# A change to a kernel

A Trainium2 kernel in raw Bass. Each change is traced through the code before it is run; then its result is given, and at the end why.

## The inputs

The reference program's inputs, by name, type and shape:

~~~text
L0_attn_x: float32 [16, 256, 128]
L0_attn_ln_g: float32 [128]
L0_attn_ln_b: float32 [128]
L0_attn_w_qkv: float32 [1024, 128]
L0_attn_w_out: float32 [128, 512]
L0_ffn_router_w: float32 [128, 8]
L0_ffn_router_b: float32 [8]
L0_ffn_sw1: float32 [128, 256]
L0_ffn_sb1: float32 [256]
L0_ffn_sw2: float32 [256, 128]
L0_ffn_sb2: float32 [128]
L0_ffn_rw1: float32 [8, 128, 256]
L0_ffn_rb1: float32 [8, 256]
L0_ffn_rw2: float32 [8, 256, 128]
L0_ffn_rb2: float32 [8, 128]
L1_attn_ln_w: float32 [128]
L1_attn_ln_b: float32 [128]
L1_attn_uv_w: float32 [640, 128]
L1_attn_uv_b: float32 [640]
L1_attn_gamma: float32 [2, 128]
L1_attn_beta: float32 [2, 128]
L1_attn_w: float32 [127]
L1_attn_o_w: float32 [128, 256]
L1_attn_o_b: float32 [128]
L1_ffn_gate_w: float32 [32, 128]
L1_ffn_gate_bias: float32 [32]
L1_ffn_expert_gate: float32 [32, 64, 128]
L1_ffn_expert_up: float32 [32, 64, 128]
L1_ffn_expert_down: float32 [32, 128, 64]
L1_ffn_shared_gate: float32 [128, 128]
L1_ffn_shared_up: float32 [128, 128]
L1_ffn_shared_down: float32 [128, 128]
~~~

## The kernel

This version passes the check below. Parts that the changes do not touch are left out, as marked.

~~~python
from contextlib import ExitStack
import numpy as np
import concourse.bass as bass
from concourse import mybir
F32 = mybir.dt.float32
F32R = mybir.dt.float32r
BF16 = mybir.dt.bfloat16
ALU = mybir.AluOpType
ACT = mybir.ActivationFunctionType
AX_X = mybir.AxisListType.X
P = 128
SEQS, SEQ, D = 16, 256, 128
G = 2
TOK = G * SEQ
TILES = TOK // P
STEPS = SEQS // G
LAST = STEPS - 1
HEADS, DH, WINDOW = 8, 64, 128
# ... lines 19 to 22 left out
CH1 = E1 * HID1 // P
GROUPS = 4
GE = 256
RING = 4
# ... lines 27 to 31 left out
C_LN0G, C_LN0B, C_B1, C_UVB, C_GAMMA, C_BETA, C_OB, C_LN1G, C_LN1B, C_B2 = 0, 1, 2, 20, 23, 25, 27, 28, 29, 30
COLS = 39
# ... lines 34 to 41 left out
    def at(self, s, i=None):
        done = s * self.per_step + (self.per_step if i is None else i + 1)
        return self.sem, done * self.unit
# ... lines 45 to 52 left out
class Waits:
    def __init__(self, engine):
        self.engine, self.met = engine, {}
    def wait_ge(self, sem, value):
        if value > self.met.get(sem, 0):
            self.met[sem] = value
            self.engine.wait_ge(sem, value)
def two_layers(nc, A, out):
    pe, act, dve, pool, sp = nc.tensor, nc.scalar, nc.vector, nc.gpsimd, nc.sync
    with ExitStack() as ctx:
# ... lines 63 to 66 left out
        def event(name, per_step=1, unit=1):
            return Event(semaphore(name), per_step, unit)
# ... lines 69 to 73 left out
        xin = sb("xin", [P, 2, TILES, D])
        cols = weight("cols", [P, COLS])
        wide = sb("wide", [P, PAIRS, TOK])
        wqk_whole, wv_whole = wide[:, 0, :], wide[:, 1, :]
        uvw_whole = wide[:, 2:4, :].rearrange("p a t -> p (a t)")[:, 0:5 * P]
        for name, whole in (("wqk", wqk_whole), ("wv", wv_whole), ("uvw", uvw_whole)):
# ... lines 80 to 84 left out
        wb = sb("wb", [P, 2 * RING, TOK])
# ... lines 86 to 89 left out
        wo0 = weight("wo0", [P, 4, D])
        w2 = weight("w2", [P, E0 + 1, 2, D])
# ... lines 92 to 94 left out
        wo1 = weight("wo1", [P, 2, D])
        sd = weight("sd", [P, P])
        ed = weight("ed", [P, CH1, D])
# ... lines 98 to 104 left out
        eg = sb("eg", [P, 2, CH1, P], F32R)
        eu = sb("eu", [P, 2, CH1, P], F32R)
        ident = sb("ident", [P, P])
# ... lines 108 to 110 left out
        x1 = sb("x1", [P, TILES, D])
        x1s = sb("x1s", [P, TILES, D])
        y1r = sb("y1r", [P, TILES, D])
        y0r = sb("y0r", [P, TILES, D])
# ... lines 115 to 119 left out
        yc = [sb("yc0", [P, 2, TOK], F32R), sb("yc1", [P, 2, TOK], F32R)]
        zc = sb("zc", [P, 2, TOK], F32R)
# ... lines 122 to 128 left out
        wt0 = sb("wt0", [E0, TOK])
        qka = sb("qka", [P, 2, TOK])
        qks = sb("qks", [P, 2, TOK])
        rtmp = sb("rtmp", [P, 2, TOK])
        qr = sb("qr", [P, PAIRS, TOK])
        kr = sb("kr", [P, PAIRS, TOK])
# ... lines 135 to 141 left out
        atc = sb("atc", [P, 4, TOK])
        hid = pw[:, :, :, :].rearrange("p r (a b) k -> p (r a) (b k)", b=2)
        z0r = y1r
        lay = pt[:, 1, 4:8, :].rearrange("p a q -> p (a q)")
        wden = pt[0:HEADS, 0, 4:8, :].rearrange("p a q -> p (a q)")
        acc0 = lay
        out0 = [[(y0r if s else x1s)[:, :, :].rearrange("p t d -> p (t d)"),
                 pt[:, 0, 4:8, :].rearrange("p a q -> p (a q)")] for s in range(STEPS)]
        def rows_of(ap):
            return ap.rearrange("p (t d) -> p t d", d=D)
        z1r = orow = rows_of(wide[:, 3, :])
# ... lines 153 to 165 left out
        wt1 = sb("wt1", [E1, TOK])
# ... lines 167 to 173 left out
        gu = sb("gu", [P, 2, TOK])
# ... lines 175 to 177 left out
        hh = [atc[:, n, :] for n in range(3)] + [
            pt[:, n // 2, 4 * (n % 2):4 * (n % 2) + 4, :].rearrange("p a q -> p (a q)") for n in range(3)]
        ps = ctx.enter_context(nc.psum_tensor("ps", [P, 8, 512], F32))
        scratch0 = nc.dram_tensor("scratch0", (E0, TOK), F32).ap()
        scratch2 = nc.dram_tensor("scratch2", (HEADS, TOK), F32).ap()
        scratch1 = nc.dram_tensor("scratch1", (E1, TOK), F32).ap()
        def bank(k):
            return ps[:, k, :]
# ... lines 186 to 190 left out
        ACC = 7
# ... lines 192 to 200 left out
        def columns1(s):
            return yc[1 if s == LAST else 0]
        LOADED = {n: semaphore("w_" + n) for n in weights}
        X = [event("x_even", 1, 16), event("x_odd", 1, 16)]
        OUT = event("out", 1, 16)
        SCRATCH0, SCRATCH1, SCRATCH2 = (event(n, 1, 16) for n in ("scratch0", "scratch1", "scratch2"))
        DEN_WIDE = event("den_wide", 2, 16)
        WB = [semaphore(f"wb{k}") for k in range(RING)]
        STAGED = [semaphore(f"staged{k}") for k in range(2)]
        CONSTANTS, IDENT, SHORT_IDENT = event("constants"), event("ident"), event("short_ident")
        VARIANCE, RSTD = [event("variance0"), event("variance1")], [event("rstd0"), event("rstd1")]
        SHIFT = [event("shift0"), event("shift1")]
        Y0_ROWS, Z0_ROWS, Y1_ROWS, Z1_ROWS = (event(n) for n in ("y0_rows", "z0_rows", "y1_rows", "z1_rows"))
        Y0_TURNED, Z0_TURNED, Y1_TURNED, Z1_TURNED = (event(n) for n in (
            "y0_turned", "z0_turned", "y1_turned", "z1_turned"))
        Y0_HIGH, Y0_LOW, Y1_COLS, Y1_HIGH, Y1_LOW = (event(n) for n in (
            "y0_high", "y0_low", "y1_cols", "y1_high", "y1_low"))
        Z0_HIGH, Z0_COLS, Z0_LOW, Z1_HIGH, Z1_COLS, Z1_LOW = (event(n) for n in (
            "z0_high", "z0_cols", "z0_low", "z1_high", "z1_cols", "z1_low"))
        WQK_SPLIT, WV_SPLIT, UVW_SPLIT = event("wqk_split"), event("wv_split"), event("uvw_split")
        PROJECTED, SWAPPED, STRAIGHT, TURNED_K, TURNED_Q, ROPED_K, ROPED = (event(n, PAIRS) for n in (
            "projected", "swapped", "straight", "turned_k", "turned_q", "roped_k", "roped"))
        VALUES, VALUE_ROWS = event("values", TILES), event("value_rows", TILES)
        SCORES, MAXIMA, INVERTED, WEIGHED = (event(n, UNITS) for n in (
            "scores", "maxima", "inverted", "weighed"))
        OUT_COLS = event("out_cols", PAIRS)
        EXPS, TRANSPOSED, PT = (event(n, 2 * UNITS) for n in ("exps", "transposed", "pt"))
        DEN_TURNED, DEN_COPIED, NORMALISED = event("den_turned"), event("den_copied"), event("normalised", PAIRS)
        LOGITS0, LOGITS0_ROWS, LOGITS0_LESS, EXP0, WEIGHTS0, WEIGHTS0_TURNED, WT0 = (event(n) for n in (
            "logits0", "logits0_rows", "logits0_less", "exp0", "weights0", "weights0_turned", "wt0"))
        UP0, GELU, DOWN0 = (event(n, 2 * (E0 + 1)) for n in ("up0", "gelu", "down0"))
        WEIGHTED0, ADDED0 = event("weighted0", E0), event("added0", E0 - 2)
        ATTENTION_OUT, JOINED0 = event("attention_out"), event("joined0")
        LAY0, ROWS0, X1, X1S = event("lay0"), event("rows0"), event("x1"), event("x1s")
        LOGITS1, TANH1, WEIGHTS1, WEIGHTS1_TURNED, WT1 = (
            event(n) for n in ("logits1", "tanh1", "weights1", "weights1_turned", "wt1"))
        UV, UV_SILU, AFFINE, SWAPPED1, TURNED1, ROPED1 = (event(n, k) for n, k in (
            ("uv", 3), ("uv_silu", 3), ("affine", 2), ("swapped1", 2), ("turned1", 2), ("roped1", 2)))
        V1, V1_BIASED, V1_SILU, QK1, KERNEL1, KV1, GATED = (event(n, 2) for n in (
            "v1", "v1_biased", "v1_silu", "qk1", "kernel1", "kv1", "gated"))
# ... lines 241 to 246 stand in the diff
        def wb_layer0(k, s):
            return WB[k], 16 * (s + 1) + 64 * max(0, s - 1)
        def wb_layer1(n, s):
            return WB[n % RING], 16 * min(s + 2, STEPS) + 64 * s + 32 * (n // RING + 1)
        def hh_event(s, c):
            if c < 0:
                return HH_WEIGHED.at(s, 0)
            return HH_POOL.at(s, c) if c < CH1 - 2 else HH_DVE.at(s, c - (CH1 - 2))
# ... lines 255 to 260 left out
        first_loads = ["cols", "wqk", "wv", "rope0", "rw0", "gw", "w1"]
        load_order = first_loads + [n for n in weights if n not in first_loads]
        def load(engine, name):
            t, src = weights[name]
            engine.dma_start(t[tuple(slice(None) for _ in t.shape)], src).then_inc(LOADED[name], 16)
        staged = [("sgu", 0)] + [(n, c) for n in ("eg", "eu") for c in range(0, CH1, 4)]
        SPLIT_RW0, SPLIT_W1, SPLIT_STAGED = 0, 1, 4
        def staging(n):
            name, c = staged[n]
            chunks = 2 if name == "sgu" else 4
            half = gu[:, n % 2, :].rearrange("p (c k) -> p c k", k=P)[:, 0:chunks, :]
            src = A["sgu"] if name == "sgu" else A[name][:, c:c + 4, :]
# ... lines 273 to 278 stand in the diff
            for n, name in enumerate(load_order):
                if n % 2 == 0:
                    load(sp, name)
            sp.dma_start(xin[:, 1, :, :], A["x"][1]).then_inc(*X[1].one)
            def stage(n):
                if n >= 2:
                    w.wait_ge(*LOW.at(0, SPLIT_STAGED + n - 2))
                half, src, _ = staging(n)
                sp.dma_start(half, src).then_inc(STAGED[n % 2], 16)
            def weights_layer0_out(s):
# ... lines 289 to 292 left out
                for k in range(RING):
                    w.wait_ge(*(wb_layer0(k, 0) if s == 1 else wb_layer1(RING + k, s - 2)) if s else (WB[k], 0))
                if s:
                    by_token = bass.AP(tensor=scratch0.tensor, offset=0, ap=[[1, P], [P, E0 * TILES]])
                    with nc.allow_non_contiguous_dma(reason="a weight of 4 bytes goes to each row"):
                        sp.dma_start(by_token, wr0[:, :, :].rearrange("p e t -> p (e t)")).then_inc(*SCRATCH0.one)
                else:
                    sp.dma_start(scratch0, wt0[:, :]).then_inc(*SCRATCH0.one)
            def weights_layer0(s):
# ... lines 302 to 304 left out
                for k in range(RING):
                    if s == 1:
                        w.wait_ge(*WEIGHTED0.at(0, 2 * k + 1))
                    elif s:
                        w.wait_ge(*HH_WEIGHED.at(s - 2, 1 + 2 * (RING + k) + 1))
                    src = bass.AP(tensor=scratch0.tensor, offset=2 * k * TOK,
                                  ap=[[0, P], [TOK, 2], [1, TOK]])
                    sp.dma_start(wb[:, 2 * k:2 * k + 2, :], src).then_inc(WB[k], 16)
            def weights_layer1(s, n):
                k = n % RING
                if n == 0:
                    w.wait_ge(*WT1.at(s))
                    sp.dma_start(scratch1, wt1[:, :]).then_inc(*SCRATCH1.one)
                w.wait_ge(*SCRATCH1.at(s))
                if n >= RING:
                    w.wait_ge(*HH_WEIGHED.at(s, 1 + 2 * (n - RING) + 1))
                elif s < LAST:
                    w.wait_ge(*WEIGHTED0.at(s + 1, 2 * k + 1))
                else:
                    w.wait_ge(*HH_WEIGHED.at(s - 1, 1 + 2 * (RING + k) + 1))
                for par in range(2):
                    src = bass.AP(tensor=scratch1.tensor, offset=(4 * n + par) * TOK,
                                  ap=[[0, 64], [2 * TOK, 2], [1, TOK]])
                    sp.dma_start(wb[64 * par:64 * par + 64, 2 * k:2 * k + 2, :], src).then_inc(WB[k], 16)
            def denominators(s):
                w.wait_ge(*DEN_COPIED.at(s))
                w.wait_ge(*DEN_WIDE.at(s - 1))
                sp.dma_start(scratch2, wden).then_inc(*SCRATCH2.one)
# ... lines 333 to 340 left out
                w.wait_ge(*OUT.at(s - 2))
                for par in range(2):
                    src = bass.AP(tensor=scratch2.tensor, offset=par * TOK,
                                  ap=[[0, 64], [2 * TOK, PAIRS], [1, TOK]])
                    sp.dma_start(wide[64 * par:64 * par + 64, :, :], src).then_inc(*DEN_WIDE.one)
            def output(s):
                w.wait_ge(*OUT_ROWS.at(s))
                sp.dma_start(out[s], orow[:, :, :]).then_inc(*OUT.one)
            for s in range(STEPS):
# ... lines 350 to 359 left out
                if s > 1:
                    output(s - 2)
# ... lines 362 to 364 left out
                    stage(6)
                denominators(s)
                if s:
                    for n in range(RING):
                        weights_layer1(s - 1, n)
                if s + 2 < STEPS:
                    w.wait_ge(*X1.at(s))
                    sp.dma_start(xin[:, s % 2, :, :], A["x"][s + 2]).then_inc(*X[s % 2].one)
# ... lines 373 to 383 stand in the diff
            def take(k):
                if k in freed:
                    w.wait_ge(*freed[k])
            def turn_rows(src, k, done, emptied):
                take(k)
                for t in range(TILES):
                    m = pe.transpose(bank(k)[:, t * P:(t + 1) * P], src[:, t, :], ident[:, :])
                m.then_inc(*done.one)
# ... lines 392 to 408 left out
            def project(s, p, k):
                w.wait_ge(*WQK_SPLIT.at(0))
                w.wait_ge(*Z0_HIGH.at(s))
                take(k)
# ... lines 413 to 418 left out
            def values(s, t, k):
                w.wait_ge(*WV_SPLIT.at(0))
                take(k)
# ... lines 422 to 426 left out
            def scores(s, u):
                p, g = u // G, u % G
                banks = [score_bank(u, par) for par in range(2)]
                for b in banks:
                    take(b)
                    pe.matmul(ps[:, b, P:3 * P], short_ident[:, :],
                              mask[:, :, :].rearrange("p q k -> p (q k)"), start=True, stop=False,
                              skip_group_check=True)
                w.wait_ge(*ROPED_K.at(s, p))
                w.wait_ge(*ROPED.at(s, p))
                for qt in range(2):
                    for par, b in enumerate(banks):
                        rows = slice(64 * par, 64 * par + 64)
                        q0 = g * SEQ + qt * P
                        m = pe.matmul(ps[:, b, qt * SEQ:(qt + 1) * SEQ], qr[rows, p, q0:q0 + P],
                                      kr[rows, p, g * SEQ:(g + 1) * SEQ], start=False, stop=True,
                                      skip_group_check=True)
                m.then_inc(*SCORES.one)
                for par, b in enumerate(banks):
                    freed[b] = EXPS.at(s, 2 * u + par)
            def turn(s, u, par):
                k = TURN_BANKS[par]
                w.wait_ge(*EXPS.at(s, 2 * u + par))
                take(k)
                for j in range(4):
                    kt, qt = j // 2, j % 2
                    m = pe.transpose(bank(k)[:, j * P:(j + 1) * P],
                                     pw[:, u % 2, 2 * par + qt, kt * P:(kt + 1) * P], ident[:, :])
                m.then_inc(*TRANSPOSED.one)
                freed[k] = PT.at(s, 2 * u + par)
            def weigh(s, u):
# ... lines 458 to 460 left out
                if g == 0:
                    take(b)
# ... lines 463 to 473 left out
            def turn_denominators(s, k):
                w.wait_ge(*INVERTED.at(s))
                take(k)
                for t in range(TILES):
                    m = pe.transpose(bank(k)[0:HEADS, t * P:(t + 1) * P], rden[:, t, :], ident[:, :])
                m.then_inc(*DEN_TURNED.one)
                freed[k] = DEN_COPIED.at(s)
            def logits0(s, k):
                w.wait_ge(*Y0_LOW.at(s))
                w.wait_ge(*LOW.at(0, SPLIT_RW0))
                take(k)
                for t in range(TILES):
                    c, rows = 2 * E0 * t, slice(t * P, (t + 1) * P)
                    pe.matmul(bank(k)[:, c:c + 2 * E0], columns0(s)[:, 0, rows],
                              rw0[:, :, :].rearrange("p a e -> p (a e)"), start=True, stop=False,
                              skip_group_check=True)
                    m = pe.matmul(bank(k)[:, c:c + E0], columns0(s)[:, 1, rows], rw0[:, 0, :],
                                  start=False, stop=True, skip_group_check=True)
                m.then_inc(*LOGITS0.one)
                freed[k] = LOGITS0_ROWS.at(s)
            def turn_weights0(s, k):
                w.wait_ge(*WEIGHTS0.at(s))
                take(k)
                for t in range(TILES):
                    m = pe.transpose(bank(k)[0:E0, t * P:(t + 1) * P], wr0[:, :, t], ident[:, :])
# ... lines 499 to 503 left out
            def up0_half(s, e, c):
# ... lines 505 to 508 left out
                take(k)
# ... lines 510 to 512 left out
            def down0(s, e):
                w.wait_ge(LOADED["w2"], 16)
                k = ACC if e == E0 else DOWNS0[e % 2]
                for c in range(2):
                    n = 2 * place0(e) + c
                    w.wait_ge(*GELU.at(s, n))
                    if c == 0:
                        take(k)
# ... lines 521 to 523 left out
            def attention_out(s):
                w.wait_ge(LOADED["wo0"], 16)
                w.wait_ge(*NORMALISED.at(s))
                for c in range(4):
                    m = pe.matmul(bank(ACC), wo0[:, c, :], atc[:, c, :], start=False, stop=c == 3)
                m.then_inc(*ATTENTION_OUT.one)
            def rows0(s, k):
                w.wait_ge(*LAY0.at(s))
                take(k)
                for t in range(TILES):
                    m = pe.transpose(bank(k)[:, t * P:(t + 1) * P], lay[:, t * P:(t + 1) * P], ident[:, :])
                m.then_inc(*ROWS0.one)
                freed[k] = X1.at(s)
            def rows1(s, k):
                w.wait_ge(*LAY1.at(s))
                take(k)
                for t in range(TILES):
# ... lines 541 to 546 stand in the diff
                take(k)
                for t in range(TILES):
                    m = pe.matmul(bank(k)[:, t * E1:(t + 1) * E1], y1f[s][:, t * P:(t + 1) * P], gw[:, :],
                                  start=True, stop=True)
                m.then_inc(*LOGITS1.one)
                freed[k] = TANH1.at(s)
            def turn_weights1(s, k):
                w.wait_ge(*WEIGHTS1.at(s))
                take(k)
                for t in range(TILES):
                    m = pe.transpose(bank(k)[0:E1, t * P:(t + 1) * P], wr1[:, t, :], ident[:, :])
                m.then_inc(*WEIGHTS1_TURNED.one)
                freed[k] = WT1.at(s)
            def uv(s, c, i, k):
                w.wait_ge(*UVW_SPLIT.at(0))
                w.wait_ge(*Z1_LOW.at(s))
                take(k)
# ... lines 564 to 568 left out
            def v1(s, h, k):
                take(k)
                for t in range(2):
                    tt = 2 * h + t
                    half, rows = bank(k)[:, t * GE:(t + 1) * GE], slice(tt * P, (tt + 1) * P)
                    pe.matmul(half, zc[:, 0, rows], uvw[:, 0, 3 * P:5 * P], start=True, stop=False)
                    pe.matmul(half, zc[:, 0, rows], uvw[:, 1, 3 * P:5 * P], start=False, stop=False)
                    m = pe.matmul(half, zc[:, 1, rows], uvw[:, 0, 3 * P:5 * P], start=False, stop=True)
                m.then_inc(*V1.one)
                freed[k] = V1_BIASED.at(s, h)
            def qk1(s, g, k):
                w.wait_ge(*ROPED1.at(s, 1))
                take(k)
# ... lines 582 to 587 left out
            def kv1(s, g, k):
                w.wait_ge(*KERNEL1.at(s, g))
                w.wait_ge(*V1_SILU.at(s, 1))
                take(k)
# ... lines 592 to 598 left out
            def up1(s, c):
# ... lines 600 to 602 left out
                gate, upw = [[sgu[:, part, n, :] if c < 0 else m[:, part, c, :] for part in range(2)]
                             for n, m in enumerate((eg, eu))]
                take(bg)
                long_product(bg, *gate, columns1(s)).then_inc(*GATE.one)
                freed[bg] = SILU.at(s, c + 1)
                take(bu)
                long_product(bu, *upw, columns1(s)).then_inc(*UP.one)
                freed[bu] = HH_WEIGHED.at(s, c + 1)
            def down1(s, c):
                w.wait_ge(LOADED["ed"], 16)
                w.wait_ge(LOADED["sd"], 16)
# ... lines 614 to 619 stand in the diff
            def gated_out(s):
                w.wait_ge(LOADED["wo1"], 16)
                w.wait_ge(*GATED.at(s, 1))
                for ec in range(2):
                    m = pe.matmul(bank(ACC), wo1[:, ec, :], gu[:, ec, :], start=False, stop=False)
                m.then_inc(*GATED_OUT.one)
            def attention(s):
                first, second = s == 0, s == 1
# ... lines 628 to 631 left out
                for u in range(UNITS):
# ... lines 633 to 644 left out
                    if u == 0 and s > 1:
                        rows1(s - 2, 1)
# ... lines 647 to 675 left out
            def experts0(s):
                x, n, more = s - 1, s + 1, s < LAST
# ... lines 678 to 687 left out
                if s > 1:
                    turn_weights1(x, 6)
# ... lines 690 to 721 left out
            def experts0_and_chain1(s):
# ... lines 723 to 754 left out
                turn_weights1(x, 3)
                down0(s, 7)
            def experts1(s):
                x, n, more = s - 1, s + 1, s < LAST
# ... lines 759 to 791 left out
                    up1(x, c + 3)
                qk1(s, 0, 6)
                qk1(s, 1, 2)
                for c in range(8, 10):
                    down1(x, c)
                    up1(x, c + 3)
                kv1(s, 0, 3)
                kv1(s, 1, 6)
# ... lines 800 to 818 stand in the diff
            turn_y0(0, 7)
            project(0, 0, 2)
            project(0, 1, 3)
            project(0, 2, 0)
            project(0, 3, 1)
            for t, k in enumerate((4, 5, 4, 5)):
                values(0, t, k)
            for s in range(STEPS):
                attention(s)
                if s == 1:
                    experts0_and_chain1(s)
                else:
                    experts0(s)
# ... lines 832 to 837 stand in the diff
            gated_out(LAST)
            up1(LAST, 2)
            for c in range(CH1):
# ... lines 841 to 847 stand in the diff
                if n % 2:
                    load(act, name)
            def copy(dst, src, done):
                act.activation(dst, src, ACT.Copy).then_inc(*done.one)
            def affine_cols(k, g, b, high, done):
                w.wait_ge(LOADED["cols"], 16)
                for dst, e in ((zc[:, 0, :], high), (bank(k), done)):
                    act.activation(dst, bank(k), ACT.Identity, bias=cols[:, b:b + 1],
                                   scale=cols[:, g:g + 1]).then_inc(*e.one)
# ... lines 857 to 864 left out
            def y1_high(s):
                w.wait_ge(*Y1_COLS.at(s))
                if s < LAST:
# ... lines 868 to 879 left out
            def exps(s, u, par):
# ... lines 881 to 886 left out
                for qt in range(2):
                    j = 2 * par + qt
                    m = act.activation(
                        pw[:, u % 2, j, :], ps[:, score_bank(u, par), qt * SEQ:(qt + 1) * SEQ], ACT.Exp,
                        bias=nmax[:, u % 3, j:j + 1], scale=1.0, accum_out=den[:, u % 3, j:j + 1])
# ... lines 892 to 913 left out
            def gelu_half(s, e, c):
# ... lines 915 to 920 left out
                act.activation(hid[:, n % 4, :], bank(UPS0[n % 2]), ACT.Gelu,
                               bias=cols[:, C_B1 + 2 * e + c:C_B1 + 2 * e + c + 1],
                               scale=1.0).then_inc(*GELU.one)
            def lay1(s):
                w.wait_ge(*DOWN.at(s))
                act.activation(lay[:, :], bank(ACC), ACT.Identity, bias=cols[:, C_OB:C_OB + 1],
                               scale=1.0).then_inc(*LAY1.one)
            def normalise(layer, twice, s, dst, src, done):
                w.wait_ge(*SHIFT[layer].at(s))
                for t in range(TILES):
                    m = act.activation(dst[:, t, :], src[:, t, :], ACT.Identity,
                                       bias=shift[:, layer, twice, t:t + 1],
                                       scale=rstd[:, layer, twice, t:t + 1])
# ... lines 934 to 938 left out
            def z0_rows(s):
                w.wait_ge(*X1S.at(s - 2))
# ... lines 941 to 946 left out
            def tanh1(s, k):
                w.wait_ge(*LOGITS1.at(s))
                act.activation(er1[:, :], bank(k)[:, 0:TILES * E1], ACT.Tanh, scale=0.5).then_inc(*TANH1.one)
# ... lines 950 to 953 left out
            def uv_silu(s, c, i, dst, k):
# ... lines 955 to 959 left out
                act.activation(dst, bank(k), ACT.Silu, bias=cols[:, C_UVB + c:C_UVB + c + 1],
                               scale=1.0).then_inc(*UV_SILU.one)
            def affine1(s):
# ... lines 963 to 967 left out
                for i in range(2):
                    act.activation(affine(s, i), bs[:, :], ACT.Identity, bias=cols[:, C_BETA + i:C_BETA + i + 1],
                                   scale=cols[:, C_GAMMA + i:C_GAMMA + i + 1]).then_inc(*AFFINE.one)
# ... lines 971 to 973 left out
            def silu(s, c):
                w.wait_ge(*GATE.at(s, c + 1))
                if c >= 2:
                    w.wait_ge(*hh_event(s, c - 3))
                else:
                    if s < LAST:
                        w.wait_ge(*NORMALISED.at(s + 1))
                    if s:
                        w.wait_ge(*hh_event(s - 1, (14, 15, 13)[c + 1]))
                act.activation(sgl[:, (c + 1) % 3, :], bank(UPS1[2 * ((c + 1) % 2)]), ACT.Silu).then_inc(*SILU.one)
# ... lines 984 to 1031 left out
            def experts0(s):
                x, n, more = s - 1, s + 1, s < LAST
# ... lines 1034 to 1077 left out
            def experts1(s):
                x, n, more = s - 1, s + 1, s < LAST
                silu(x, -1)
                silu(x, 0)
                if more:
                    y0_rows(n)
                silu(x, 1)
                if more:
                    y0_high(n, 3)
                silu(x, 2)
                z1_rows(s)
                silu(x, 3)
                z1_cols(s, 6)
                silu(x, 4)
                y1_rows(s)
                silu(x, 5)
# ... lines 1094 to 1096 left out
                silu(x, 6)
                uv_silu(s, 0, 1, ut[s][0], 2)
                uv_silu(s, 1, 2, ut[s][1], 3)
                silu(x, 7)
                tanh1(s, 2)
                silu(x, 8)
                v1_silu(s, 0)
                silu(x, 9)
                v1_silu(s, 1)
                if not more:
# ... lines 1107 to 1115 stand in the diff
                    exps(n, 0, 0)
                    exps(n, 0, 1)
                lay1(x)
            w.wait_ge(*IDENT.at(0))
            act.activation(short_ident[:, :], ident[:, :], ACT.Identity).then_inc(*SHORT_IDENT.one)
            z0_rows(0)
            y0_rows(0)
            z0_cols(0, 6)
            y0_high(0, 7)
            for t, k in enumerate((4, 5, 4, 5)):
                value_rows(0, t, k)
            for s in range(STEPS):
                attention(s)
                if s == 1:
                    experts0_and_chain1(s)
                else:
                    experts0(s)
                if s:
# ... lines 1134 to 1140 stand in the diff
                instruction.then_inc(*DVE_OWN.one())
                w.wait_ge(*DVE_OWN.last())
            def variance(layer, src):
                for t in range(TILES):
                    m = dve.bn_stats(stats[:, layer, t, :], src[:, t, :])
                own(m)
                for t in range(TILES):
                    m = dve.bn_aggr(mv[:, layer, t, :], stats[:, layer, t, :])
                own(m)
                dve.tensor_scalar(ve[:, layer, 0, :], mv[:, layer, :, 1], EPS, None, ALU.add)
                dve.tensor_scalar(ve[:, layer, 1, :], mv[:, layer, :, 1], 1.0 + EPS, EPS * EPS,
                                  ALU.mult, ALU.add).then_inc(*VARIANCE[layer].one)
# ... lines 1153 to 1168 left out
            def z0_low(s, k):
                w.wait_ge(*Z0_COLS.at(s))
                dve.tensor_tensor(zc[:, 1, :], bank(k), zc[:, 0, :].bitcast(F32), ALU.subtract).then_inc(*Z0_LOW.one)
# ... lines 1172 to 1193 left out
            def rope_out(s, p, k):
                h = p % 2
                w.wait_ge(*STRAIGHT.at(s, p))
                if s != 2:
                    w.wait_ge(*TURNED_K.at(s, p))
                    dve.tensor_tensor(kr[:, p, :], kr[:, p, :], rtmp[:, h, :], ALU.add).then_inc(*ROPED_K.one)
                w.wait_ge(*TURNED_Q.at(s, p))
                dve.tensor_tensor(qr[:, p, :], bank(k) if s else qka[:, h, :], qr[:, p, :],
                                  ALU.add).then_inc(*ROPED.one)
# ... lines 1203 to 1231 left out
            def rank(gt, eq, rk, value, n):
# ... lines 1233 to 1238 left out
                own(dve.tensor_tensor(gt[:, :, :, :], gt[:, :, :, :], eq[:, :, :, :], ALU.add))
                own(dve.tensor_reduce(rk[:, :], gt[:, :, :, :].rearrange("p t e f -> p (t e) f"),
                                      AX_X, ALU.add))
            def route0_logits(s, k):
# ... lines 1243 to 1245 left out
                own(dve.tensor_tensor(lg0[:, :, :], parts[:, :, 0, :], spread(rb0[:, :], [(0, TILES), (1, E0)]),
                                      ALU.add))
                dve.tensor_tensor(lg0[:, :, :], parts[:, :, 1, :], lg0[:, :, :], ALU.add).then_inc(*LOGITS0_ROWS.one)
# ... lines 1249 to 1260 left out
            def route0_weights(s):
                w.wait_ge(*EXP0.at(s))
                w.wait_ge(*SCRATCH0.at(s - 1))
                own(dve.tensor_reduce(sm0[:, :], pr0[:, :, :], AX_X, ALU.add))
# ... lines 1265 to 1270 left out
            def weigh0(s, e):
                w.wait_ge(LOADED["cols"], 16)
# ... lines 1273 to 1282 left out
                dve.scalar_tensor_tensor(
                    out=out0[s][e % 2] if e else acc0, in0=bank(DOWNS0[e % 2]), scalar=cols[:, C_B2 + e:C_B2 + e + 1],
                    in1=wb[:, e, :], op0=ALU.add, op1=ALU.mult).then_inc(*WEIGHTED0.one)
            def join0(s):
                w.wait_ge(*ATTENTION_OUT.at(s))
                w.wait_ge(*ADDED0.at(s))
                dve.scalar_tensor_tensor(
                    out=acc0, in0=bank(ACC), scalar=cols[:, C_B2 + E0:C_B2 + E0 + 1], in1=acc0,
                    op0=ALU.add, op1=ALU.add).then_inc(*JOINED0.one)
            def lay0(s):
                w.wait_ge(*JOINED0.at(s))
                w.wait_ge(*WEIGHTED0.at(s))
                dve.tensor_tensor(lay[:, :], acc0, out0[s][(E0 - 1) % 2], ALU.add).then_inc(*LAY0.one)
            def x1_rows(s, k):
                w.wait_ge(*ROWS0.at(s))
                w.wait_ge(*X1S.at(s - 1))
                dve.tensor_tensor(x1[:, :, :], xin[:, s % 2, :, :], bank(k).rearrange("p (t d) -> p t d", d=D),
                                  ALU.add).then_inc(*X1.one)
            def out_rows(s, k):
                w.wait_ge(*ROWS1.at(s))
                w.wait_ge(*X1S.at(s))
                w.wait_ge(*OUT.at(s - 1))
                w.wait_ge(*GATED.at(min(s + 1, LAST)))
                dve.tensor_tensor(orow[:, :, :], x1s[:, :, :], bank(k).rearrange("p (t d) -> p t d", d=D),
                                  ALU.add).then_inc(*OUT_ROWS.one)
            flat = ch1[:, :, :].rearrange("p t (g e) -> p (t g) e", g=GROUPS)
            def route1_scores(s):
                w.wait_ge(LOADED["gb"], 16)
                w.wait_ge(*TANH1.at(s))
                own(dve.tensor_scalar(sc1[:, :, :].rearrange("p t e -> p (t e)"), er1[:, :], 0.5, 0.5,
                                      ALU.mult, ALU.add))
                own(dve.tensor_tensor(ch1[:, :, :], sc1[:, :, :], spread(gb[:, :], [(0, TILES), (1, E1)]),
                                      ALU.add))
            def route1_groups(s):
# ... lines 1317 to 1319 left out
                own(dve.tensor_tensor(gs1[:, :, :].rearrange("p t g -> p (t g)"),
                                      top[:, :, 0], top[:, :, 1], ALU.add))
            def route1_mask(s):
# ... lines 1323 to 1327 left out
                own(dve.tensor_scalar(mk1[:, :, :], mk1[:, :, :], 0.0, None, ALU.add))
# ... lines 1329 to 1335 left out
            def route1_weights(s):
                own(dve.tensor_tensor(mr1[:, :, :], mr1[:, :, :], mk1[:, :, :], ALU.not_equal))
                own(dve.tensor_tensor(mr1[:, :, :], mr1[:, :, :], sc1[:, :, :], ALU.mult))
                own(dve.tensor_reduce(sm1[:, :], mr1[:, :, :], AX_X, ALU.add))
                own(dve.tensor_scalar(sm1[:, :], sm1[:, :], 1e-20, None, ALU.add))
# ... lines 1341 to 1348 left out
            def v1_bias(s, h, k):
                w.wait_ge(LOADED["vb"], 16)
                w.wait_ge(*V1.at(s, h))
                w.wait_ge(*ROPED_K.at(min(s + 1, LAST)))
                dve.tensor_tensor(vrow[h][:, :, :], bank(k).rearrange("p (t e) -> p t e", e=GE),
                                  spread(vb[:, :], [(0, 2), (1, GE)]), ALU.add).then_inc(*V1_BIASED.one)
            def rope1_add(s, i):
# ... lines 1356 to 1358 left out
                dve.tensor_tensor(qa1[:, i, :], affine(s, i), qs1[:, i, :], ALU.add).then_inc(*ROPED1.one)
# ... lines 1360 to 1362 left out
            def kernel1(s, g, k):
                w.wait_ge(LOADED["relb"], 16)
                w.wait_ge(*QK1.at(s, g))
                own(dve.scalar_tensor_tensor(
                    out=kk[s][:, g, :, :], in0=bank(k).rearrange("p (j i) -> p j i", i=SEQ),
                    scalar=float(D) ** -0.5, in1=flipped, op0=ALU.mult, op1=ALU.add))
# ... lines 1369 to 1382 left out
            def weighted(s, c):
                h, k = (c + 1) % len(hh), UPS1[2 * ((c + 1) % 2) + 1]
                w.wait_ge(*UP.at(s, c + 1))
                if c < 0:
                    w.wait_ge(*DOWN.at(s - 1))
                    w.wait_ge(*SILU.at(s, 0))
                    dve.tensor_tensor(hh[h], bank(k), sgl[:, 0, :], ALU.mult).then_inc(*HH_WEIGHED.one)
                    return
                if c >= 5:
                    w.wait_ge(*DOWN.at(s, c - 5))
                w.wait_ge(*wb_layer1(c // 2, s))
                dve.tensor_tensor(hh[h], bank(k), wb[:, c % (2 * RING), :], ALU.mult).then_inc(*HH_WEIGHED.one)
                if c >= CH1 - 2:
                    w.wait_ge(*SILU.at(s, c + 1))
                    w.wait_ge(*HH_WEIGHED.at(s, c + 1))
                    dve.tensor_tensor(hh[h], hh[h], sgl[:, (c + 1) % 3, :], ALU.mult).then_inc(*HH_DVE.one)
            def split_high(high, whole):
                dve.tensor_copy(high, whole).then_inc(*HIGH.one)
            def attention(s):
# ... lines 1402 to 1408 left out
                for u in range(UNITS):
# ... lines 1410 to 1415 left out
                    if u == 1 and s > 1:
                        out_rows(s - 2, 1)
# ... lines 1418 to 1442 left out
            def experts0(s):
                x, n, first, more = s - 1, s + 1, s == 0, s < LAST
# ... lines 1445 to 1448 left out
                if more:
                    z0_low(n, 3)
# ... lines 1451 to 1483 left out
            def experts0_and_chain1(s):
# ... lines 1485 to 1489 left out
                rope1_add(x, 1)
                weigh0(s, 0)
                kernel1(x, 0, 6)
                kernel1(x, 1, 2)
                weigh0(s, 1)
                y1_low(x)
                route1_scores(x)
                weigh0(s, 2)
# ... lines 1498 to 1505 stand in the diff
                weigh0(s, 4)
                rope_in(n, 1, 2)
                rope_out(n, 0, 6)
                route1_weights(x)
                rope_out(n, 1, 2)
                weigh0(s, 5)
                rope_in(n, 2, 6)
                weigh0(s, 6)
# ... lines 1514 to 1519 left out
            def experts1(s):
                x, n, more = s - 1, s + 1, s < LAST
                weighted(x, -1)
                x1_rows(s, 6)
                weighted(x, 0)
                variance1(s)
                weighted(x, 1)
                if more:
                    y0_low(n, 3)
                weighted(x, 2)
                shifts(1, s)
                weighted(x, 3)
                z1_low(s, 6)
                weighted(x, 4)
# ... lines 1534 to 1537 left out
                weighted(x, 5)
                weighted(x, 6)
# ... lines 1540 to 1543 left out
                weighted(x, 7)
                v1_bias(s, 0, 6)
                rope1_add(s, 0)
                weighted(x, 8)
                v1_bias(s, 1, 3)
                rope1_add(s, 1)
                weighted(x, 9)
                route1_scores(s)
                weighted(x, 10)
# ... lines 1553 to 1555 left out
                weighted(x, 11)
# ... lines 1557 to 1561 left out
                weighted(x, 12)
# ... lines 1563 to 1566 left out
                weighted(x, 13)
                if not more:
                    route1_weights(s)
                weighted(x, 14)
                if more:
                    maxima(n, 0)
                weighted(x, 15)
# ... lines 1574 to 1581 left out
            z0_low(0, 6)
# ... lines 1583 to 1586 left out
            dve.wait_ge(LOADED["rw0"], 16)
            split_high(rw0[:, 0, :], rw0_whole[:, :])
            rope_in(0, 2, 0)
            for s in range(STEPS):
                attention(s)
                if s == 1:
                    experts0_and_chain1(s)
                else:
# ... lines 1595 to 1604 stand in the diff
                instruction.then_inc(*POOL_OWN.one())
                w.wait_ge(*POOL_OWN.last())
            def constants():
                own(pool.memset(ident[:, :], 0.0))
                pool.affine_select(out=ident[:, :], in_=ident[:, :], compare_op=ALU.not_equal, fill=1.0,
                                   base=0, pattern=[[-1, P]], channel_multiplier=1).then_inc(*IDENT.one)
                pool.memset(half_power[:, :, :], -0.5)
                own(pool.memset(mask[:, :, :], 0.0))
                for qt, sign in enumerate((1, -1)):
# ... lines 1614 to 1634 left out
            def add0(s, e):
# ... lines 1636 to 1638 left out
                pool.tensor_tensor(acc0, acc0, out0[s][e % 2], ALU.add).then_inc(*ADDED0.one)
            def gate_hidden(s, c):
                h = (c + 1) % len(hh)
                w.wait_ge(*HH_WEIGHED.at(s, c + 1))
                w.wait_ge(*SILU.at(s, c + 1))
                pool.tensor_tensor(hh[h], hh[h], sgl[:, (c + 1) % 3, :], ALU.mult).then_inc(*HH_POOL.one)
# ... lines 1645 to 1649 left out
            def shortcut(s):
                w.wait_ge(*Y1_ROWS.at(s))
                w.wait_ge(*OUT_ROWS.at(s - 1))
                pool.tensor_tensor(x1s[:, :, :], x1[:, :, :], y1r[:, :, :], ALU.add).then_inc(*X1S.one)
            def rope_add_k(s, p):
# ... lines 1655 to 1657 left out
                pool.tensor_tensor(kr[:, p, :], kr[:, p, :], rtmp[:, p % 2, :], ALU.add).then_inc(*ROPED_K.one)
            def rope_add_q(s, p):
                w.wait_ge(*ROPED.at(s, p - 1))
                w.wait_ge(*TURNED_Q.at(s, p))
                pool.tensor_tensor(qr[:, p, :], qr[:, p, :], qka[:, p % 2, :], ALU.add).then_inc(*ROPED.one)
# ... lines 1663 to 1677 left out
            def split_w1(i):
                w.wait_ge(LOADED["w1"], 16)
                rows = slice(3 * i, 3 * i + 3)
                split(w1[:, 0, rows, :], w1[:, 1, rows, :], w1_whole[:, rows, :])
            def split_staged(n):
                w.wait_ge(STAGED[n % 2], 16 * (n // 2 + 1))
                half, _, parts = staging(n)
                split(*parts, half)
# ... lines 1686 to 1709 left out
            def experts0(s):
                n, more = s + 1, s < LAST
# ... lines 1712 to 1738 left out
                if more:
                    rope_turn(n, 3)
                add0(s, 3)
                normalise(s, 3)
                add0(s, 4)
                add0(s, 5)
                add0(s, 6)
            def experts0_and_chain1(s):
# ... lines 1747 to 1754 stand in the diff
                normalise(s, 2)
                add0(s, 3)
                normalise(s, 3)
                rope_turn(n, 0)
                add0(s, 4)
                rope_add_k(n, 0)
                rope_turn(n, 1)
# ... lines 1762 to 1768 left out
            def experts1(s):
# ... lines 1770 to 1780 left out
                for c in range(8, CH1 - 2):
                    gate_hidden(x, c)
                if s < LAST:
                    shortcut(s)
# ... lines 1785 to 1799 left out
            shortcut(LAST)
            for c in range(CH1 - 2):
                gate_hidden(LAST, c)
# ... lines 1803 to 1807 left out
def shape_constants():
    f4 = np.float32
    half = np.arange(0, DH, 2).astype(np.float64)
    inv = (1.0 / 10000.0 ** (half / DH)).astype(f4).astype(np.float64)
    base = (half + 0.4 * DH) / (1.4 * DH)
    tok = np.arange(SEQ, dtype=np.float64)
    rope0 = np.zeros((P, 4, SEQ), f4)
    for part, (shift, sign, gain) in enumerate(((WINDOW, -1.0, 1.0), (2 * WINDOW, 1.0, DH ** -0.5))):
# ... lines 1816 to 1818 left out
        for head in range(2):
            rows = slice(64 * head, 64 * head + 64)
# ... lines 1821 to 1824 left out
    freq = np.power(10000.0, (np.arange(D // 2, dtype=f4) / f4(D // 2)).astype(np.float64)).astype(f4)
# ... lines 1826 to 1833 left out
def lay_out(i):
    def t(a):
        return np.asarray(a)
    rows = lambda a: t(a).reshape(STEPS, TILES, P, D).transpose(0, 2, 1, 3)
    wqkv = t(i["L0_attn_w_qkv"])
    wqk = wqkv[:HEADS * DH].reshape(HEADS, 2, DH // 2, D).transpose(3, 0, 2, 1).reshape(D, HEADS * DH)
    pair = lambda a: a.reshape(2, D // 2).transpose(1, 0).reshape(D)
    uvw, uvb = t(i["L1_attn_uv_w"]), t(i["L1_attn_uv_b"])
    base_w = uvw[2 * GE:].reshape(2, D // 2, D).transpose(1, 0, 2).reshape(D, D)
    b2 = np.concatenate([t(i["L0_ffn_rb2"]), t(i["L0_ffn_sb2"])[None]])
    b1 = np.concatenate([t(i["L0_ffn_rb1"]), t(i["L0_ffn_sb1"])[None]]).reshape(2 * (E0 + 1), P)
    cols = np.stack([t(i["L0_attn_ln_g"]), t(i["L0_attn_ln_b"]), *b1,
# ... lines 1846 to 1851 left out
    two = lambda a: t(a).reshape(CH1, 2 * HID1, D).transpose(2, 0, 1)
    return {
        "x": rows(i["L0_attn_x"]),
        "cols": cols,
# ... lines 1856 to 1859 left out
        "wo0": t(i["L0_attn_w_out"]).T.reshape(4, P, D).transpose(1, 0, 2),
        "w1": np.concatenate([t(i["L0_ffn_rw1"]), t(i["L0_ffn_sw1"])[None]]).transpose(1, 0, 2),
        "w2": np.concatenate([t(i["L0_ffn_rw2"]), t(i["L0_ffn_sw2"])[None]])
                .reshape(E0 + 1, 2, P, D).transpose(2, 0, 1, 3),
# ... lines 1864 to 1867 left out
        "wo1": t(i["L1_attn_o_w"]).T.reshape(2, P, D).transpose(1, 0, 2),
# ... lines 1869 to 1872 left out
        "ed": t(i["L1_ffn_expert_down"]).transpose(0, 2, 1).reshape(CH1, 2 * HID1, D).transpose(1, 0, 2),
# ... lines 1874 to 1876 left out
def kernel(**inputs):
# ... lines 1878 to 1883 left out
    out = nc.dram_tensor("out", (STEPS, P, TILES, D), F32, kind="ExternalOutput").ap()
# ... lines 1885 to 1887 left out
    return got.reshape(STEPS, P, TILES, D).transpose(0, 2, 1, 3).reshape(SEQS, SEQ, D)
~~~

## The check

Each version is built for the chip and then run in the instruction-level simulator with its race detector on. The run must end, and the outputs must be finite and agree with the reference within bounds. A version can fail by a data race, a semaphore race, a deadlock, NaN or inf, wrong values, a read of memory that it has not written, or a refusal by the build. The simulator fills memory that was never written with NaN and refuses most reads of bytes that still belong to an earlier tile.

## Change 1, to the kernel above

~~~diff
--- before.py
+++ after.py
@@ -241,6 +241,10 @@
         GATE, SILU, UP, HH_WEIGHED, DOWN = (event(n, CH1 + 1) for n in (
             "gate", "silu", "up", "hh_weighed", "down"))
         HH_POOL, HH_DVE = event("hh_pool", CH1 - 2), event("hh_dve", 2)
+        LAST_DOWN, LAST_LAY, LAST_TURNED = ([event(f"{n}{h}") for h in range(2)] for n in (
+            "last_down", "last_lay", "last_turned"))
+        LAST_ROWS = event("last_rows", 2)
+        LAST_OUT = event("last_out", 2, 16)
         GATED_OUT, LAY1, ROWS1, OUT_ROWS = event("gated_out"), event("lay1"), event("rows1"), event("out_rows")
         HIGH, LOW = event("high"), event("low", 13)
         DVE_OWN, POOL_OWN = Chain(semaphore("dve_own")), Chain(semaphore("pool_own"))
@@ -273,6 +277,10 @@
             parts = [sgu[:, part, :, :] if name == "sgu" else {"eg": eg, "eu": eu}[name][:, part, c:c + 4, :]
                      for part in range(2)]
             return half, src, parts
+        def output_half(engine, w, h):
+            tiles = slice(2 * h, 2 * h + 2)
+            w.wait_ge(*LAST_ROWS.at(0, h))
+            engine.dma_start(out[LAST, :, tiles, :], orow[:, tiles, :]).then_inc(*LAST_OUT.one)
         def sp_program():
             w = Waits(sp)
             sp.dma_start(xin[:, 0, :, :], A["x"][0]).then_inc(*X[0].one)
@@ -373,11 +381,14 @@
                 if s:
                     for n in range(RING, 2 * RING):
                         weights_layer1(s - 1, n)
+            for n in range(RING):
+                weights_layer1(LAST, n)
             output(LAST - 1)
-            for n in range(2 * RING):
+            for n in range(RING, 2 * RING):
                 weights_layer1(LAST, n)
-            output(LAST)
-            sp.wait_ge(*OUT.at(LAST))
+            output_half(sp, w, 0)
+            sp.wait_ge(*OUT.at(LAST - 1))
+            sp.wait_ge(*LAST_OUT.at(0))
         def pe_program():
             w = Waits(pe)
             freed = {}
@@ -541,6 +552,14 @@
                     m = pe.transpose(bank(k)[:, t * P:(t + 1) * P], lay[:, t * P:(t + 1) * P], ident[:, :])
                 m.then_inc(*ROWS1.one)
                 freed[k] = OUT_ROWS.at(s)
+            def last_rows():
+                for h, k in enumerate((4, 5)):
+                    w.wait_ge(*LAST_LAY[h].at(0))
+                    take(k)
+                    for t in range(2):
+                        columns = slice((2 * h + t) * P, (2 * h + t + 1) * P)
+                        m = pe.transpose(bank(k)[:, t * P:(t + 1) * P], lay[:, columns], ident[:, :])
+                    m.then_inc(*LAST_TURNED[h].one)
             def logits1(s, k):
                 w.wait_ge(LOADED["gw"], 16)
                 w.wait_ge(*Y1_COLS.at(s))
@@ -614,6 +633,11 @@
                 w.wait_ge(*hh_event(s, c))
                 if c < 0:
                     take(ACC)
+                if s == LAST and c == CH1 - 1:
+                    for h, columns in enumerate((slice(0, TOK // 2), slice(TOK // 2, TOK))):
+                        pe.matmul(bank(ACC)[:, columns], ed[:, c, :], hh[(c + 1) % len(hh)][:, columns], start=False,
+                                  stop=True, skip_group_check=True).then_inc(*LAST_DOWN[h].one)
+                    return
                 pe.matmul(bank(ACC), sd[:, :] if c < 0 else ed[:, c, :], hh[(c + 1) % len(hh)], start=c < 0,
                           stop=c == CH1 - 1).then_inc(*DOWN.one)
                 freed[ACC] = LAY1.at(s)
@@ -800,19 +824,17 @@
                 for c in range(10, 12):
                     down1(x, c)
                     up1(x, c + 3)
-                if not more:
-                    turn_weights1(s, 6)
                 if more:
                     scores(n, 0)
                 down1(x, 12)
                 up1(x, 15)
+                if not more:
+                    turn_weights1(s, 6)
                 down1(x, 13)
                 down1(x, 14)
                 if more:
                     scores(n, 1)
                 down1(x, 15)
-                if not more:
-                    rows1(x, 1)
             w.wait_ge(*CONSTANTS.at(0))
             w.wait_ge(*SHORT_IDENT.at(0))
             turn_z0(0, 6)
@@ -832,6 +854,7 @@
                 if s:
                     experts1(s)
             up1(LAST, -1)
+            rows1(LAST - 1, 2)
             up1(LAST, 0)
             down1(LAST, -1)
             up1(LAST, 1)
@@ -841,7 +864,7 @@
                 down1(LAST, c)
                 if c + 3 < CH1:
                     up1(LAST, c + 3)
-            rows1(LAST, 4)
+            last_rows()
         def act_program():
             w = Waits(act)
             for n, name in enumerate(load_order):
@@ -1107,9 +1130,9 @@
                     y1_high(s)
                 for c in range(10, 15):
                     silu(x, c)
+                silu(x, 15)
                 if not more:
                     wt1_copy(s, 6)
-                silu(x, 15)
                 if more:
                     y1_high(s)
                     exp0(n)
@@ -1134,7 +1157,10 @@
                     experts1(s)
             for c in range(-1, CH1):
                 silu(LAST, c)
-            lay1(LAST)
+            w.wait_ge(*LAST_DOWN[0].at(0))
+            act.activation(lay[:, 0:TOK // 2], bank(ACC)[:, 0:TOK // 2], ACT.Identity, bias=cols[:, C_OB:C_OB + 1],
+                           scale=1.0).then_inc(*LAST_LAY[0].one)
+            output_half(act, w, 1)
         def dve_program():
             w = Waits(dve)
             def own(instruction):
@@ -1498,8 +1524,8 @@
                 route1_groups(x)
                 gate1(x, 0, 3)
                 gate1(x, 1, 2)
+                z0_low(n, 6)
                 route1_mask(x)
-                z0_low(n, 6)
                 weigh0(s, 3)
                 rope_in(n, 0, 6)
                 route1_top(x)
@@ -1595,10 +1621,21 @@
                     experts0(s)
                 if s:
                     experts1(s)
-            out_rows(LAST - 1, 1)
-            for c in range(-1, CH1):
+            weighted(LAST, -1)
+            out_rows(LAST - 1, 2)
+            for c in range(CH1):
                 weighted(LAST, c)
-            out_rows(LAST, 4)
+            w.wait_ge(*LAST_DOWN[1].at(0))
+            dve.tensor_scalar(lay[:, TOK // 2:TOK], bank(ACC)[:, TOK // 2:TOK], cols[:, C_OB:C_OB + 1], None,
+                              ALU.add).then_inc(*LAST_LAY[1].one)
+            w.wait_ge(*X1S.at(LAST))
+            w.wait_ge(*OUT.at(LAST - 1))
+            for h, k in enumerate((4, 5)):
+                tiles = slice(2 * h, 2 * h + 2)
+                w.wait_ge(*LAST_TURNED[h].at(0))
+                dve.tensor_tensor(orow[:, tiles, :], x1s[:, tiles, :],
+                                  bank(k)[:, 0:TOK // 2].rearrange("p (t d) -> p t d", d=D),
+                                  ALU.add).then_inc(*LAST_ROWS.one)
         def pool_program():
             w = Waits(pool)
             def own(instruction):
@@ -1747,8 +1784,8 @@
                 x, n = s - 1, s + 1
                 rope1_turn(x, 0)
                 rope1_turn(x, 1)
+                shortcut(x)
                 normalise(s, 0)
-                shortcut(x)
                 normalise(s, 1)
                 add0(s, 1)
                 add0(s, 2)
~~~

### Trace

1. The hunks, in order.
- Events: LAST_DOWN, LAST_LAY and LAST_TURNED, a pair each; LAST_ROWS (2 per step); LAST_OUT (2 per step, unit 16).
- `output_half`: stores two tiles of `orow` to `out[LAST]`.
- SP tail: `weights_layer1(LAST, 0..3)` moves ahead of `output(LAST - 1)`; the end waits on OUT and LAST_OUT.
- PE `last_rows`: transposes of `lay` into banks 4 and 5.
- PE `down1`: the last product is split into two column halves of bank ACC = 7.
- PE `experts1`: `turn_weights1(s, 6)` goes after `up1(x, 15)`; `rows1(x, 1)` leaves and becomes `rows1(LAST - 1, 2)` after `up1(LAST, -1)`; the tail calls `last_rows`.
- ACT: `wt1_copy(s, 6)` goes after `silu(x, 15)`; the last `lay` becomes a half copy, then a store.
- DVE: `z0_low(n, 6)` goes ahead of `route1_mask`; the tail is reordered and split.
- Pool: `shortcut(x)` goes ahead of `normalise(s, 0)`.

2. Counts of the new events. LAST_DOWN[h], LAST_LAY[h] and LAST_TURNED[h] get one increment each and are awaited at 1. LAST_ROWS gets two from DVE: `at(0, 0)` is 1 and `at(0, 1)` is 2. LAST_OUT gets 16 from SP's store and 16 from ACT's; `LAST_OUT.at(0)` is 32, the full sum, so either arrival order satisfies it only when both have landed. `OUT.at(LAST - 1)` is 7 * 16 = 112, and seven `output` calls remain (s = 0..6). The counts agree.

3. SP order: does the early `weights_layer1(LAST, ...)` deadlock? LAST is 7. For k = 0..3 it waits for `HH_WEIGHED.at(6, 1 + 2 * (RING + k) + 1)`, at most index 16, which is `weighted(6, 15)` in `experts1(7)`. That needs nothing of SP that comes later. Next, `output(6)` waits for OUT_ROWS(6), which DVE makes after `weighted(7, -1)`. That one needs UP(7, 0), SILU(7, 0) and DOWN of step 6, none of which needs the `wb` loads of n >= 4. No cycle appears.

4. What else did the old position of `output(6)` order? At n == 0 the code is `w.wait_ge(*WT1.at(s))` and then `sp.dma_start(scratch1, wt1[:, :])`. This overwrites the DRAM tensor that the `wb` loads of step 6 read: `src = bass.AP(tensor=scratch1.tensor, offset=(4 * n + par) * TOK, ...)`. The last of those is n = 7 (rows 28 to 31), which signals WB[3].
The only printed consumer wait for it is `w.wait_ge(*wb_layer1(c // 2, s))` at c = 14, in `weighted(6, 14)`.
Before the change, `output(6)` came first and waited for OUT_ROWS(6), made by `out_rows(LAST - 1, 1)` after all of `experts1`, hence after `weighted(6, 15)`. In the middle steps `output(s - 2)` likewise precedes `weights_layer1(s - 1, 0)`.
That wait no longer precedes the write.

5. Does `WT1.at(7)` imply that the n = 7 load landed? WT1(7) comes from `wt1_copy(7, 6)` on ACT, now after `silu(6, 15)`. That silu waits for GATE(6, 16) and `hh_event(6, 12)`, which is HH_POOL for c = 12, after `gate_hidden(6, 12)` and so after `weighted(6, 12)`. That covers n = 6 only.
The copy also needs `turn_weights1(7, 6)` on PE, after `up1(6, 15)`. The second bank of `up1(6, 15)` was last used by `up1(6, 13)`, freed by HH_WEIGHED of `weighted(6, 13)`: again n = 6. `down1(6, 12)` needs hh of c = 12.
WEIGHTS1(7) comes from `route1_weights(s)`, called right after `weighted(x, 13)` and before `weighted(x, 14)`. No printed line on the chain reaches `weighted(6, 14)`.
Bank 6's own `freed` entry and the body of `wt1_copy` are left out in part; no printed line of theirs supplies the wait.

6. Does being on one SP queue order the two DMAs? The Trainium skill's DMA page says descriptors start in order on one engine, that nothing orders DMAs across the 16 engines, and that the completion semaphore is the available ordering. The n = 7 loads spread over partitions with rows repeated, and the store goes out by expert row, so the engines need not match. The SP program itself awaits WB[3] nowhere between. The write of `scratch1` for step 7 and the read of it for step 6 therefore have no order in the printed code. In time the loads were released by `weighted(6, 7)`, long before, so the values would normally be right; the pair is still unordered.

7. Bank 7 at the end. PE issues two matmuls into `bank(ACC)[:, columns]`, columns 0:256 and 256:512, each incrementing its own LAST_DOWN[h]. ACT does `w.wait_ge(*LAST_DOWN[0].at(0))` and then reads `bank(ACC)[:, 0:TOK // 2]`. Does anything hold ACT until the second matmul is done? No: LAST_DOWN[1] is awaited by DVE alone. The second matmul directly follows the first on PE, so PE writes bank 7 while ACT may read it, on all four quadrants. The bytes are disjoint.
The PSUM page of the Trainium skill states that two engines on one bank and quadrant at once collide even at disjoint columns.

8. The second reader: DVE waits for LAST_DOWN[1] and reads columns 256:512 of the same bank. ACT's read of columns 0:256 and this read have no wait between them in either direction. The same page counts a ScalarE read beside a VectorE read in one bank × quadrant as a collision too. This is a second unordered pair in bank 7.

9. Accumulation in the split. Both halves have `start=False`, and the earlier products wrote all 512 columns, so the has_written bits are set and both halves add. Values close.

10. `lay` reuse. `rows1(6, 2)` reads `lay` on PE before the last matmuls. ACT writes half 0 after LAST_DOWN[0] and DVE half 1 after LAST_DOWN[1]; matmuls complete in program order, so the read is over. `hh` takes `pt[:, 0, 0:4]`, `pt[:, 0, 4:8]` and `pt[:, 1, 0:4]`, not `lay` at `pt[:, 1, 4:8]`. Closed.

11. `orow` and banks 4 and 5. DVE waits for `OUT.at(LAST - 1)` before overwriting `orow`, and for `X1S.at(LAST)`. `last_rows` calls `take(k)` and awaits LAST_LAY[h]; each half has its own bank, 256 columns wide. The DVE scalar `cols[:, C_OB:C_OB + 1]` is a legal [P, 1] operand in SBUF. Closed.

12. `rows1(6, 2)` takes bank 2 and sets `freed[2]` to OUT_ROWS(6). DVE runs `weighted(7, -1)` first, whose inputs PE issued just before, then `out_rows(6, 2)`. No cycle, even if a later `up1` uses bank 2. `shortcut(0)` needs only Y1_ROWS(0) and the vacuous OUT_ROWS of step -1. For `z0_low(2, 6)`, the lines feeding bank 6 are left out.

13. Weighing. Nothing shows a hang, a wrong count or an illegal operand. Two orderings are missing: the DRAM write of `scratch1` at step 7 against the n = 7 load of step 6, met first in the program, and the bank 7 overlap of PE, ACT and DVE, which the back-to-back issue makes nearly certain. Both are unordered accesses, so the forecast is a data race.

Verdict before the run: it fails with a data race (chance of passing: 8 in 100).

### Result

The version failed with a data race.

~~~text
RaceCondition: Single-core race (core 0)
WRITE(scratch1) without proper synchronization with prior op READ(scratch1) that updates s_wb3 to 560, but this WRITE only waited on s_wb3 >= 544. Both are SDMA packets (numbered per (queue, engine) ring, over the whole run, in the order their producers registered them): prior is packets on HWDGE queue of SP (qSPDynamicHW) engines 0,1,2,3,4,5,6,7,8,9,10,11,12,13,14,15 (#214 on engine 0); current is packets on HWDGE queue of SP (qSPDynamicHW) engines 0,1,2,3,4,5,6,7,8,9,10,11,12,13,14,15 (#216 on engine 0): the two DMAs spray these bytes over their engines differently (or the simulator does not [cut]
Prior Instruction I-473 :  SP DMACopy wait:S[s_hh_weighed]>=111 out=[dt.float32@wb_set+3072:[[4096, 64], [512, 2], [1, 512]]] in=[dt.float32@scratch1_set+14336:[[0, 64], [1024, 2], [1, 512]]] queue=qSPDynamicHW mode=Copy oob_is_err=True cce_op=AluOpType.bypass single_packet=False ant_dge_precooked=False  update:S[s_wb3]+=16
Current Instruction I-476 :  SP DMACopy wait:S[s_wt1]>=8 out=[dt.float32@scratch1_set:[[512, 32], [1, 512]]] in=[dt.float32@wt1_set:[[512, 32], [1, 512]]] queue=qSPDynamicHW mode=Copy oob_is_err=True cce_op=AluOpType.bypass single_packet=False ant_dge_precooked=True  update:S[s_scratch1]+=16
~~~

## Why change 1 failed

Another version passed the same check. Against the failing version (the hunks that bear on the fault; 2 others are left out):

~~~diff
--- before.py
+++ after.py
@@ -322,6 +320,9 @@
                 k = n % RING
                 if n == 0:
                     w.wait_ge(*WT1.at(s))
+                    if s == LAST:
+                        for r in range(RING):
+                            w.wait_ge(*wb_layer1(RING + r, s - 1))
                     sp.dma_start(scratch1, wt1[:, :]).then_inc(*SCRATCH1.one)
                 w.wait_ge(*SCRATCH1.at(s))
                 if n >= RING:
@@ -633,11 +634,6 @@
                 w.wait_ge(*hh_event(s, c))
                 if c < 0:
                     take(ACC)
-                if s == LAST and c == CH1 - 1:
-                    for h, columns in enumerate((slice(0, TOK // 2), slice(TOK // 2, TOK))):
-                        pe.matmul(bank(ACC)[:, columns], ed[:, c, :], hh[(c + 1) % len(hh)][:, columns], start=False,
-                                  stop=True, skip_group_check=True).then_inc(*LAST_DOWN[h].one)
-                    return
                 pe.matmul(bank(ACC), sd[:, :] if c < 0 else ed[:, c, :], hh[(c + 1) % len(hh)], start=c < 0,
                           stop=c == CH1 - 1).then_inc(*DOWN.one)
                 freed[ACC] = LAY1.at(s)
@@ -1157,9 +1153,11 @@
                     experts1(s)
             for c in range(-1, CH1):
                 silu(LAST, c)
-            w.wait_ge(*LAST_DOWN[0].at(0))
-            act.activation(lay[:, 0:TOK // 2], bank(ACC)[:, 0:TOK // 2], ACT.Identity, bias=cols[:, C_OB:C_OB + 1],
-                           scale=1.0).then_inc(*LAST_LAY[0].one)
+            w.wait_ge(*DOWN.at(LAST))
+            for h in range(2):
+                half = slice(h * TOK // 2, (h + 1) * TOK // 2)
+                act.activation(lay[:, half], bank(ACC)[:, half], ACT.Identity, bias=cols[:, C_OB:C_OB + 1],
+                               scale=1.0).then_inc(*LAST_LAY.one)
             output_half(act, w, 1)
         def dve_program():
             w = Waits(dve)
@@ -1625,14 +1623,11 @@
             out_rows(LAST - 1, 2)
             for c in range(CH1):
                 weighted(LAST, c)
-            w.wait_ge(*LAST_DOWN[1].at(0))
-            dve.tensor_scalar(lay[:, TOK // 2:TOK], bank(ACC)[:, TOK // 2:TOK], cols[:, C_OB:C_OB + 1], None,
-                              ALU.add).then_inc(*LAST_LAY[1].one)
             w.wait_ge(*X1S.at(LAST))
             w.wait_ge(*OUT.at(LAST - 1))
             for h, k in enumerate((4, 5)):
                 tiles = slice(2 * h, 2 * h + 2)
-                w.wait_ge(*LAST_TURNED[h].at(0))
+                w.wait_ge(*LAST_TURNED.at(0, h))
                 dve.tensor_tensor(orow[:, tiles, :], x1s[:, tiles, :],
                                   bank(k)[:, 0:TOK // 2].rearrange("p (t d) -> p t d", d=D),
                                   ALU.add).then_inc(*LAST_ROWS.one)
~~~

The message pairs two DMAs on SP's queue. I-473 reads `scratch1` from element 14336 = 28 * 512, so `4 * n + par` is 28 and n = 7, par = 0. Its wait of 111 is 6 * 17 + 9, so the step is 6. I-476 is the step-7 `sp.dma_start(scratch1, wt1[:, :])`, after `WT1.at(7)` = 8.

For n = 7 at step 6, `wb_layer1` gives 128 + 384 + 64 = 576, and the par = 0 load brings `s_wb3` to 560. The write's chain of waits vouches only for 544, the value for n = 3. The first wait for 576 stands in `weighted(6, 14)`, and `WT1` does not depend on that call.

In the earlier kernel `output(LAST - 1)` came first and waited for `OUT_ROWS` of step 6, which DVE made after `weighted(6, 14)`. The change moved the first four `weights_layer1(LAST, n)` calls ahead of it.

The repair's `w.wait_ge(*wb_layer1(RING + r, s - 1))` waits for 576 on each `WB`, so all step-6 loads have landed. That cures it.

The deciding rule comes from the message and the Trainium skill's DMA page: nothing orders DMAs across the 16 engines, and completion semaphores do. A chip could therefore load step-7 weights into step 6; how likely that is, nothing shown here tells (not run).

The trace in hindsight. The forecast was right. Steps 4 and 5 decided it: the moved `scratch1` write lost the wait of `output(6)`, and `WT1` does not reach `weighted(6, 14)`.

Step 5 has one false phrase, "That covers n = 6 only": DVE runs `weighted` in order, so n = 0 to 6 are covered, and the message's 544 is n = 3.

Steps 6 and 13 guess at timing: "the values would normally be right" and "nearly certain" (not run). Steps 5 and 12 lean on left-out lines.

The result settles the DRAM pair. The bank 7 pairs of steps 7 and 8 were not reported. The passing version has neither: one product increments `DOWN`, ACT waits for `DOWN.at(LAST)` and copies both halves, and DVE's tail no longer reads that bank.

To carry over. When a DMA that overwrites a DRAM scratch tensor is moved ahead of another call on its queue, list the waits that call supplied. Check that for each DMA reading the old contents one still covers its completion, since sharing the queue does not order the two when they spray these bytes over their engines differently.
